# Extra discarded matmuls on the tensor queue around the router logits and the shared expert's result transpose

A Trainium2 kernel in raw Bass, reviewed for correctness before it was run.

## The reference

~~~python
import numpy as np
import jax
import jax.numpy as jnp
def _softmax(x, axis=-1):
    return jax.nn.softmax(x, axis=axis)
def _gelu(x):
    return jax.nn.gelu(x, approximate=True)
def _silu(x):
    return jax.nn.silu(x)
def _sigmoid(x):
    return jax.nn.sigmoid(x)
def _layernorm(x, axis=-1, eps=1e-05):
    m = jnp.mean(x, axis=axis, keepdims=True)
    v = jnp.var(x, axis=axis, keepdims=True)
    return (x - m) / jnp.sqrt(v + eps)
def _scatter_add(tgt, idx, src, axis=0):
    return tgt.at[idx].add(src)
def _segment_sum(src, seg, n):
    return jax.ops.segment_sum(src, seg, n)
kernel_name = 'mk_adaln_d1_jaxref_r8_cb290e'
def setup_inputs(seed: int=0):
    np.random.seed(seed)
    _w = jnp.asarray
    def _L0_attn_setup():
        import jax, jax.numpy as jnp
        import numpy as np
        B, T, DM = (1, 1024, 128)
        DS, DC, EXP = (16, 4, 2)
        DI = DM * EXP
        key = jax.random.key(seed)
        ks = jax.random.split(key, 6)
        sc = lambda k, shape, s: jax.random.normal(k, shape, jnp.float32) * s
        return {'x': jax.random.normal(ks[0], (B, T, DM), jnp.float32), 'W_in': sc(ks[1], (DM, 2 * DI), 0.02), 'conv_w': sc(ks[2], (DI, 1, DC), 0.2), 'conv_b': jnp.zeros((DI,), jnp.float32), 'W_x': sc(ks[3], (DI, 2 * DS + 1), 0.02), 'A_log': jnp.log(jnp.arange(1, DS + 1, dtype=jnp.float32)), 'D': jnp.ones((DI,), jnp.float32), 'W_out': sc(ks[4], (DI, DM), 0.02)}
    _L0_attn_in = _L0_attn_setup()
    def _L0_ffn_setup():
        import jax, jax.numpy as jnp
        import numpy as np
        B, S, D = (4, 256, 128)
        E = 8
        TOPK = 2
        I = 938
        def _swiglu(x, gate_up, down):
            h = jnp.einsum('bsd,fd->bsf', x, gate_up)
            g, u = jnp.split(h, 2, axis=-1)
            return jnp.einsum('bsi,di->bsd', jax.nn.silu(g) * u, down)
        key = jax.random.key(seed)
        ks = jax.random.split(key, 6)
        scale = 1.0 / np.sqrt(D)
        return {'hidden_states': jax.random.normal(ks[0], (B, S, D), dtype=jnp.float32), 'gate_weight': jax.random.normal(ks[1], (E, D), dtype=jnp.float32) * scale, 'shared_gate_up': jax.random.normal(ks[2], (2 * I, D), dtype=jnp.float32) * scale, 'shared_down': jax.random.normal(ks[3], (D, I), dtype=jnp.float32) * (1.0 / np.sqrt(I)), 'experts_gate_up': jax.random.normal(ks[4], (E, 2 * I, D), dtype=jnp.float32) * scale, 'experts_down': jax.random.normal(ks[5], (E, D, I), dtype=jnp.float32) * (1.0 / np.sqrt(I))}
    _L0_ffn_in = _L0_ffn_setup()
    _L0_c = _w((lambda *s: np.random.randn(*s).astype(np.float32) * 0.05)(16, 128))
    _L0_wmod = _w((lambda *s: np.random.randn(*s).astype(np.float32) * 0.05)(128, 6 * 128) * 128 ** (-0.5))
    _d = {'L0_attn_x': _L0_attn_in['x'], 'L0_attn_W_in': _L0_attn_in['W_in'], 'L0_attn_conv_w': _L0_attn_in['conv_w'], 'L0_attn_conv_b': _L0_attn_in['conv_b'], 'L0_attn_W_x': _L0_attn_in['W_x'], 'L0_attn_A_log': _L0_attn_in['A_log'], 'L0_attn_D': _L0_attn_in['D'], 'L0_attn_W_out': _L0_attn_in['W_out'], 'L0_ffn_gate_weight': _L0_ffn_in['gate_weight'], 'L0_ffn_shared_gate_up': _L0_ffn_in['shared_gate_up'], 'L0_ffn_shared_down': _L0_ffn_in['shared_down'], 'L0_ffn_experts_gate_up': _L0_ffn_in['experts_gate_up'], 'L0_ffn_experts_down': _L0_ffn_in['experts_down'], 'L0_c': _L0_c, 'L0_wmod': _L0_wmod}
    _x0 = _d['L0_attn_x']
    _d['L0_attn_x'] = jax.random.normal(jax.random.fold_in(jax.random.key(seed), 1), (16, 256, 128), dtype=_x0.dtype)
    del _x0
    return _d
def reference(L0_attn_x, L0_attn_W_in, L0_attn_conv_w, L0_attn_conv_b, L0_attn_W_x, L0_attn_A_log, L0_attn_D, L0_attn_W_out, L0_ffn_gate_weight, L0_ffn_shared_gate_up, L0_ffn_shared_down, L0_ffn_experts_gate_up, L0_ffn_experts_down, L0_c, L0_wmod):
    def _L0_attn_ref(x, W_in, conv_w, conv_b, W_x, A_log, D, W_out):
        import jax, jax.numpy as jnp
        import numpy as np
        B, T, DM = (1, 1024, 128)
        DS, DC, EXP = (16, 4, 2)
        DI = DM * EXP
        Bq, Tq, _ = x.shape
        xz = x @ W_in
        xc, z = jnp.split(xz, 2, axis=-1)
        xcT = jnp.transpose(xc, (0, 2, 1))
        conv = jax.lax.conv_general_dilated(xcT, conv_w, window_strides=(1,), padding=[(DC - 1, 0)], feature_group_count=DI)
        conv = conv + conv_b[None, :, None]
        xs = jax.nn.silu(jnp.transpose(conv, (0, 2, 1)))
        x_dbl = xs @ W_x
        delta = jax.nn.softplus(x_dbl[..., :1])
        Bp = x_dbl[..., 1:1 + DS]
        Cp = x_dbl[..., 1 + DS:]
        A = -jnp.exp(A_log)
        A_bar = jnp.exp(delta * A)
        B_bar = delta * Bp
        def step(h, inp):
            a_t, b_t, x_t, c_t = inp
            h = a_t[:, None, :] * h + b_t[:, None, :] * x_t[:, :, None]
            y_t = jnp.einsum('bdn,bn->bd', h, c_t)
            return (h, y_t)
        h0 = jnp.zeros((Bq, DI, DS), xs.dtype)
        seq = (jnp.swapaxes(A_bar, 0, 1), jnp.swapaxes(B_bar, 0, 1), jnp.swapaxes(xs, 0, 1), jnp.swapaxes(Cp, 0, 1))
        _, ys = jax.lax.scan(step, h0, seq)
        y = jnp.swapaxes(ys, 0, 1) + D * xs
        y = y * jax.nn.silu(z)
        return y @ W_out
    def _L0_ffn_ref(hidden_states, gate_weight, shared_gate_up, shared_down, experts_gate_up, experts_down):
        import jax, jax.numpy as jnp
        import numpy as np
        B, S, D = (4, 256, 128)
        E = 8
        TOPK = 2
        I = 938
        def _swiglu(x, gate_up, down):
            h = jnp.einsum('bsd,fd->bsf', x, gate_up)
            g, u = jnp.split(h, 2, axis=-1)
            return jnp.einsum('bsi,di->bsd', jax.nn.silu(g) * u, down)
        x = hidden_states
        out = _swiglu(x, shared_gate_up, shared_down)
        logits = jnp.einsum('bsd,ed->bse', x, gate_weight)
        probs = jax.nn.softmax(logits.astype(jnp.float32), axis=-1)
        top_p, sel = jax.lax.top_k(probs, TOPK)
        top_p = top_p / (jnp.sum(top_p, axis=-1, keepdims=True) + 1e-08)
        cw = jnp.sum(top_p[..., None] * jax.nn.one_hot(sel, E, dtype=top_p.dtype), axis=2)
        for e in range(E):
            y = _swiglu(x, experts_gate_up[e], experts_down[e])
            out = out + cw[..., e:e + 1] * y
        return out
    x = L0_attn_x
    mod = (_silu(L0_c) @ L0_wmod).reshape(L0_c.shape[0], 6, 1, -1)
    sa, ca, ga, sb, cb, gb = (mod[:, 0], mod[:, 1], mod[:, 2], mod[:, 3], mod[:, 4], mod[:, 5])
    ga = (2 * (ga >= 0) - 1) * jnp.maximum(jnp.abs(ga), 0.25)
    gb = (2 * (gb >= 0) - 1) * jnp.maximum(jnp.abs(gb), 0.25)
    h = _layernorm(x, axis=-1) * (1 + ca) + sa
    x = x + ga * _L0_attn_ref(h, L0_attn_W_in, L0_attn_conv_w, L0_attn_conv_b, L0_attn_W_x, L0_attn_A_log, L0_attn_D, L0_attn_W_out)
    h = _layernorm(x, axis=-1) * (1 + cb) + sb
    x = x + gb * _L0_ffn_ref(h, L0_ffn_gate_weight, L0_ffn_shared_gate_up, L0_ffn_shared_down, L0_ffn_experts_gate_up, L0_ffn_experts_down)
    return x
_drawn_inputs = setup_inputs
def setup_inputs(seed=0):
    import zlib
    import numpy as np
    out = dict(_drawn_inputs(seed))
    spreads = {'L0_attn_conv_b': (0.0, 0.1), 'L0_attn_D': (1.0, 0.2)}
    factors = {}
    for name, (base, spread) in spreads.items():
        noise = np.random.default_rng([zlib.crc32(name.encode()), seed]).standard_normal(out[name].shape)
        drawn = base * np.exp(spread * noise) if base else spread * noise
        out[name] = jnp.asarray(drawn.astype(out[name].dtype))
    for name, factor in factors.items():
        out[name] = (out[name] * factor).astype(out[name].dtype)
    return out
~~~

## The kernel before

This version passed the check below.

Parts that the change does not touch are left out, as marked.

~~~python
from contextlib import ExitStack
import numpy as np
import concourse.bass as bass
from concourse import mybir
F32 = mybir.dt.float32
F32R = mybir.dt.float32r
I32 = mybir.dt.int32
U32 = mybir.dt.uint32
ALU = mybir.AluOpType
ACT = mybir.ActivationFunctionType
AX = mybir.AxisListType
P = 128
SEQS = 16
SEQ = 256
TOKENS = SEQS * SEQ
CH = TOKENS // P
G = 8
GC = CH // G
GS = SEQS // G
GT = GC * P
DI = 2 * P
NS = 16
XD = 2 * NS + 1
TAPS = 4
BLK = 16
NB = P // BLK
LEVELS = (128, 64, 32, 16)
E = 8
FF = 938
FC = 8
FL = FF - (FC - 1) * P
UP = (FC - 1) * P
MIX = 2 * UP
DOWN = MIX + P
WC = 3 * FC * P
HALF = P // 2
SHORT = 3
TILE = 512
TR = TILE // P
REGION = TOKENS + TILE
ROW = 2 * P + 2
NOWHERE = 4 * TOKENS
SHARED = TOKENS // TILE
MAX_TILES = TOKENS // TILE
EPS = 1e-5
CONST = ("ident", "below7", "above7", "lvl6", "lvl5", "lvl4", "later16", "upto16", "before", "ones")
def constants():
# ... lines 48 to 66 left out
    seg = np.tile(np.arange(GC) > 0, E)[None, :] & (u >= 0)
# ... lines 68 to 76 left out
SMALL = {}
# ... lines 78 to 82 left out
NSMALL = _at
NCONST = 6
def adaln_block(nc, a):
    ctx = ExitStack()
    with ctx:
        def sb(name, shape, dt=F32):
            return ctx.enter_context(nc.sbuf_tensor(name, shape, dt))
        def sem(name):
            return ctx.enter_context(nc.semaphore(name))
        mods_dram = nc.dram_tensor("mods_dram", (SEQS, 4, P), F32, kind="Internal").ap()
        sorted_dram = nc.dram_tensor("sorted_dram", (E * REGION + TILE, ROW), F32, kind="Internal").ap()
        result_dram = nc.dram_tensor("result_dram", (2 * TOKENS, P), F32, kind="Internal").ap()
        mats = sb("mats", [P, len(CONST), P])
        M = {n: mats[:, i, :] for i, n in enumerate(CONST)}
        small = sb("small", [P, NSMALL])
        S = {n: small[:, o:o + k] for n, (o, k) in SMALL.items()}
# ... lines 99 to 105 left out
        gate_w = sb("gate_w", [P, E])
        gate_hi = sb("gate_hi", [P, E], F32R)
        gate_lo = sb("gate_lo", [P, E], F32R)
        c_t = sb("c_t", [P, SEQS])
# ... lines 110 to 117 left out
        X = sb("X", [P, CH, P])
# ... lines 119 to 174 left out
        stage = sb("stage", [P, WC])
        w_hi = [sb(f"w_hi{i}", [P, WC], F32R) for i in range(2)]
        w_lo = [sb(f"w_lo{i}", [P, WC], F32R) for i in range(2)]
        sg = sb("sg", [P, 3, TILE])
# ... lines 179 to 192 left out
        FIRST_ADDS = 6
        PS = ctx.enter_context(nc.psum_tensor("PS", [P, 8, 512], F32))
        NARROW = {"gate": (5,), "up": (6,), "down": 7, "turn": 5}
        WIDE = {"gate": (0, 1, 2), "up": (3, 4, 5), "down": 6, "turn": 7}
        X_BANK = (0, 1, 1, 0)
        COUNTS = PS[:, 1, 0:2 * E]
        LAST_COUNTS = PS[:, 7, 0:2 * E]
        def bank(kind, where, c=0):
            b = where[kind]
            return PS[:, b if isinstance(b, int) else b[c % len(b)], :]
# ... lines 203 to 206 left out
        def product_in(where, c):
            return prod[:, c % 3, :] if where is NARROW else bank("up", where, c)
        names = """passed first_in consts_in x_in x_more c_in setup_mem stage_clear silu_c mods_pe mods_cols mods_rows mods_out a_neg_ready
            tab_in tab_free tab_g_in tab_g_free
# ... lines 211 to 226 left out
        CUT = FC // 2
        NFIRST = 3
        EARLY = 14
        LATE = (CH - GC - EARLY) // 2
        NRAW = 7
        MAX_FIRST = 2 * TOKENS // TILE + E
# ... lines 233 to 370 left out
        def _(pool):
            V = nc.gpsimd
            def split_hi(x, buf):
                pool.wait_ge(s["raw_in"], 16 * NRAW * (x + 1))
                apart(pool)
                V.tensor_tensor(w_hi[buf][:], stage[:], M["ones"][:, 0:1].to_broadcast([P, WC]), ALU.mult).then_inc(
                    s["split_hi"], 1)
            def split_lo(x, buf):
                pool.wait_ge(s["split_hi"], x + 1)
                V.tensor_tensor(w_lo[buf][:], stage[:], w_hi[buf][:].bitcast(F32), ALU.subtract).then_inc(
                    s["split_done"], 1)
            def split_piece(g):
# ... lines 383 to 385 left out
                apart(pool)
                V.tensor_tensor(w_hi[1][:, at], stage[:, at], M["ones"][:, 0:1].to_broadcast([P, n]),
                                ALU.mult).then_inc(s["piece_hi"], 1)
                pool.wait_ge(s["piece_hi"], g)
                V.tensor_tensor(w_lo[1][:, at], stage[:, at], w_hi[1][:, at].bitcast(F32), ALU.subtract).then_inc(
                    s["piece_done"], 1)
            def low(I, c):
# ... lines 393 to 441 left out
                V.tensor_tensor(x, x, gated[:], ALU.add).then_inc(s["gated_free"], 1)
            V.memset(minus_half[:], -0.5)
            V.memset(stage[:, MIX:DOWN], 0.0)
            V.memset(stage[:, DOWN + UP:WC], 0.0).then_inc(s["stage_clear"], 1)
            V.memset(gated[:], 0.0).then_inc(s["gated_free"], 1)
            V.memset(pad[:], 0.0).then_inc(s["setup_mem"], 1)
            V.memset(xcp[:, :, :, 0:TAPS - 1], 0.0)
            pool.wait_ge(s["setup_mem"], 1)
            V.memset(pad[:, :, P + 1:P + 2], float(NOWHERE)).then_inc(s["setup_mem"], 1)
            pool.wait_ge(s["setup_mem"], 2)
            head_root(1, 0, GC)
            pool.wait_ge(s["consts_in"], 16 * NCONST)
            expand_c(0)
            head_root(2, GC, EARLY)
            def body(g, prev, head):
                pairs_by_b(g)
                if not prev:
                    head_root(3, GC + EARLY, LATE)
                    head_root(4, GC + EARLY + LATE, CH - GC - EARLY - LATE)
                if prev and head:
                    split_piece(g)
                if prev:
                    sort_rows(g - 1, 0)
                    sort_rows(g - 1, 1)
                    low(g - 1, 4)
                inverse_root(g)
                if head:
                    expand_c(g + 1)
                if prev:
                    low(g - 1, 5)
                    low(g - 1, 6)
                    low(g - 1, 7)
                    add_shared(g - 1)
            body(0, False, True)
            with pool.Fori(1, G - 1) as g:
                body(g, True, True)
            pool.wait_ge(s["piece_done"], G - 2)
            apart(pool)
            pool.sem_inc(s["split_hi"], 1)
            pool.sem_inc(s["split_done"], 1)
            body(G - 1, True, False)
            sort_rows(G - 1, 0)
            sort_rows(G - 1, 1)
            add_shared(G - 1)
            pool.wait_ge(s["plan_ready"], 1)
            def scatter():
                for r in range(TR):
                    pool.indirect_dma_start(
                        out=result_dram, out_offset=bass.IndirectOffsetOnAxis(
                            ap=aux_d[:, r:r + 1].bitcast(U32), axis=0),
                        in_=y_rows[:, r, :], in_offset=None, bounds_check=2 * TOKENS - 1,
                        oob_is_err=False).then_inc(s["results_out"], 16)
            def results(i):
                pool.wait_ge(s["y_out"], SHARED + 1 + i)
                pool.wait_ge(s["aux_read"], i + 2)
                apart(pool)
                V.tensor_copy(aux_d[:], aux_prev[:]).then_inc(s["aux_moved"], 1)
                pool.wait_ge(s["aux_moved"], i + 1)
                apart(pool)
                scatter()
            def expert(e, buf, more):
                tiles, first = tiles_of(pool, e)
                if more:
                    pool.wait_ge(s["y_bank_done"], SHARED + first)
                    split_hi(e + 2, 1 - buf)
                    split_lo(e + 2, 1 - buf)
                with pool.Fori(0, tiles) as t:
                    results(first + t + 1)
                    gates(first + t + 1)
            def gates(i):
                pool.wait_ge(s["aux_read"], i + 2)
                apart(pool)
                V.tensor_tensor(gw[:], aux_next[:, :, 2:P + 2], aux_next[:, :, 0:1].to_broadcast([P, TR, P]),
                                ALU.mult).then_inc(s["gates_ready"], 1)
            pool.wait_ge(s["gates_ready"], 1)
            apart(pool)
            scatter()
            results(0)
            gates(0)
            with pool.Fori(0, E // 2 - 1) as k:
                expert(2 * k, 1, True)
                expert(2 * k + 1, 0, True)
            expert(E - 2, 1, True)
            def add_half(g):
                pool.wait_ge(s[f"half_in{g}"], 16)
                V.tensor_tensor(tokens_of(g), tokens_of(g), half[g], ALU.add).then_inc(s["half_added"], 1)
            tiles, first = tiles_of(pool, E - 1)
            for g in range(FIRST_ADDS):
                add_half(g)
            with pool.Fori(0, tiles - 1) as t:
                results(first + t + 1)
                gates(first + t + 1)
            for g in range(FIRST_ADDS, G):
                add_half(g)
            results(first + tiles)
        @block.tensor
        def _(pe):
            def mm(out, lhsT, rhs, start=True, stop=True, **k):
                return nc.tensor.matmul(out, lhsT, rhs, start=start, stop=stop, **k)
            def turn(out, src):
                return nc.tensor.transpose(out, src, M["ident"])
            def high_part(out, buf, w0, rh, start):
                mm(out, w_lo[buf][:, w0:w0 + P], rh, start, False)
                mm(out, w_hi[buf][:, w0:w0 + P], rh, False, False)
            def low_part(out, buf, w0, rl, stop):
                return mm(out, w_hi[buf][:, w0:w0 + P], rl, False, stop)
            def gate(buf, I, c, where, low_ready=None):
                out = bank("gate", where, c)
                if where is NARROW:
                    if c == 0:
                        pe.wait_ge(s["y_out"], I)
                    else:
                        pe.wait_ge(s["silu_done"], I * FC + c)
                w0 = part_of(c) * P
                high_part(out, buf, w0, xh[:], True)
                if low_ready is not None:
                    pe.wait_ge(*low_ready)
                low_part(out, buf, w0, xl[:], True).then_inc(s["gate_done"], 1)
            def up(buf, I, c, where):
                out = bank("up", where, c)
                if where is NARROW and c:
                    pe.wait_ge(s["prod_done"], I * FC + c)
                w0 = UP + part_of(c) * P
                high_part(out, buf, w0, xh[:], True)
                low_part(out, buf, w0, xl[:], True).then_inc(s["up_done"], 1)
            def gate_up(buf, I, c, where, low_ready=None):
                if c != SHORT:
                    gate(buf, I, c, where, low_ready)
                up(buf, I, c, where)
            def down(buf, I, c, where):
                pe.wait_ge(s["ah_ready"], I * FC + c + 1)
                out, w0 = bank("down", where), DOWN + part_of(c) * P
                if c != SHORT:
                    high_part(out, buf, w0, ah[:, c % 3, :], c == 0)
                if where is WIDE:
                    pe.wait_ge(s["al_ready"], I * FC + c + 1 - (FC - CUT) * (G - 1))
                elif c < CUT:
                    pe.wait_ge(s["al_ready"], I * CUT + c + 1)
                else:
                    pe.wait_ge(s["al_late"], I * (FC - CUT) + c - CUT + 1)
                if c != SHORT:
                    last = low_part(out, buf, w0, al[:, c % 3, :], c == FC - 1)
                else:
                    mm(out, w_lo[buf][:, w0:w0 + P], ah[:, c % 3, :], False, False)
                    last = mm(out, w_hi[buf][:, w0:w0 + P], ah[:, c % 3, :], False, False)
                if c == FC - 1:
                    last.then_inc(s["y_bank_done"], 1)
                elif c < FC - 3:
                    last.then_inc(s["down_done"], 1)
            def turn_result(I, where):
                pe.wait_ge(s["y_sb_ready"], I + 1)
                out = bank("turn", where)
                for r in range(TR):
                    last = turn(out[:, r * P:(r + 1) * P], y_sb[:, r * P:(r + 1) * P])
                last.then_inc(s["yt_done"], 1)
            def turn_x(g, first, tailed):
                pe.wait_ge(s["nx_ready"], g + 1)
                if not first:
                    pe.wait_ge(s["sz_ready"], 2 * g)
                if tailed:
                    pe.wait_ge(s["xl_ready"], g - 1)
                for j in range(GC):
                    last = turn(PS[:, 0, j * P:(j + 1) * P], nx_a[:, j, :])
                last.then_inc(s["nxT_done"], 1)
            def project_in(g, m, tailed):
                if m == 1 and tailed:
                    pe.wait_ge(s["counts_read"], g - 1)
                if m == 0:
                    pe.wait_ge(s["hT_ready"], g + 1)
                elif m > 1:
                    pe.wait_ge(s["tap_ready"], 2 * g + 4 - m)
                mm(PS[:, X_BANK[m], :], w_in[:, m, :], hT[:]).then_inc(s["xz_done"], 1)
            def project_x(g):
                pe.wait_ge(s["xs_ready"], 2 * g + 2)
                for j in range(GC):
                    for h in range(2):
                        last = mm(PS[:, 2, j * XD:(j + 1) * XD], xsT[:, h, j * P:(j + 1) * P], w_x[:, h, :],
                                  h == 0, h == 1)
                last.then_inc(s["dbc_done"], 1)
            def turn_xs(g, first):
                if not first:
                    pe.wait_ge(s["y_ready"], 2 * g)
                for j in range(GC):
                    for h in range(2):
                        c0 = (j % 2) * DI + h * P
                        last = turn(PS[:, 3 + j // 2, c0:c0 + P], xsT[:, h, j * P:(j + 1) * P])
                    if j % 2:
                        last.then_inc(s["xst_done"], 1)
            def gather_c(g):
                pe.wait_ge(s["cexp_ready"], g + 1)
                pe.wait_ge(s["xst_ready"], 2 * g + 2)
                for k in range(2):
                    mm(PS[:, 3 + k, :], M["upto16"], c_exp[:, 2 * k:2 * k + 2].rearrange("p j a n -> p (j a n)")
                       ).then_inc(s["cg_done"], 1)
            def keep_warm(n):
                for _ in range(n):
                    mm(PS[0:E, 2, 512 - P:512], gate_hi[:], xh[:, 0:P])
            def sum_spans(g, filled=False):
                if filled:
                    keep_warm(10)
                pe.wait_ge(s["delta_ready"], g + 1)
                out = PS[:, 2, 256:256 + 4 * GC].rearrange("p (l j) -> p l j", l=4)
                mm(out[:, 0, 0::2], M["below7"], delta[:, 0::2])
                mm(out[:, 0, 1::2], M["above7"], delta[:, 1::2])
                for k, n in enumerate(("lvl6", "lvl5", "lvl4")):
                    mm(out[:, k + 1, :], M[n], delta[:])
                mm(PS[:, 2, 320:320 + GC * BLK], M["later16"], dl_upto[:].rearrange("p j a -> p (j a)")).then_inc(
                    s["spans_done"], 1)
            def turn_factors(g):
                pe.wait_ge(s["pq_ready"], g + 1)
                pe.wait_ge(s["cg_used"], 2 * g + 2)
                for k in range(2):
                    for j in range(GC):
                        last = turn(PS[:, 3 + k, j * P:(j + 1) * P], pq[:, k, j, :])
                    last.then_inc(s["pqT_done"], 1)
            def weigh(g):
                pe.wait_ge(s["pqT_ready"], 2 * g + 2)
                for q in range(GS):
                    mm(PS[:, 2, q * P:(q + 1) * P], pqT[0:NS, 1, 2 * q, :], pqT[0:NS, 0, 2 * q + 1, :])
                for j in range(GC):
                    last = mm(PS[:, 3, j * P:(j + 1) * P], pqT[:, 1, j, :], pqT[:, 0, j, :])
                last.then_inc(s["m_done"], 1)
            def mix(g, h):
                if h == 0:
                    pe.wait_ge(s["mT_ready"], g + 1)
                    pe.wait_ge(s["mo_ready"], g + 1)
                for q in range(GS):
                    o = PS[:, 3 + h, q * SEQ:(q + 1) * SEQ]
                    mm(o, xs_tok[:, 2 * q, h * P:(h + 1) * P], mT[:, q, 0:2, :].rearrange("p k t -> p (k t)"))
                    last = mm(o[:, P:SEQ], xs_tok[:, 2 * q + 1, h * P:(h + 1) * P], mT[:, q, 2, :], False, True,
                              skip_group_check=True)
                last.then_inc(s["y_done"], 1)
            def project_out(g, more):
                pe.wait_ge(s["y_ready"], 2 * g + 2)
                if more:
                    pe.wait_ge(s["sz_ready"], 2 * g + 3)
                for j in range(GC):
                    for h in range(2):
                        last = mm(PS[:, 1, j * P:(j + 1) * P], yT[:, h, j * P:(j + 1) * P], w_out[:, h, :],
                                  h == 0, h == 1)
                last.then_inc(s["o_done"], 1)
            def turn_h2(g, more):
                pe.wait_ge(s["h2_ready"], g + 1)
                if more:
                    pe.wait_ge(s["sz_ready"], 2 * g + 4)
                for j in range(GC):
                    last = turn(PS[:, 0, j * P:(j + 1) * P], h2[:, 0, j, 0:P])
                last.then_inc(s["h2T_done"], 1)
            def route(g):
                pe.wait_ge(s["xh_ready"], g + 1)
                pe.wait_ge(s["xl_ready"], g + 1)
                for j in range(GC):
                    o = PS[:, 1, j * E:(j + 1) * E]
                    mm(o, xl[:, j * P:(j + 1) * P], gate_hi[:], True, False)
                    mm(o, xh[:, j * P:(j + 1) * P], gate_lo[:], False, False)
                    last = mm(o, xh[:, j * P:(j + 1) * P], gate_hi[:], False, True)
                last.then_inc(s["logits_done"], 1)
            def count_picks(g, counts):
                pe.wait_ge(s["picked_ready"], g + 1)
                mm(counts[:, 0:E], M["before"], ranks[:, :, GC - 1])
                mm(counts[:, E:2 * E], M["ones"], ranks[:, :, GC - 1]).then_inc(s["counts_done"], 1)
            pe.wait_ge(s["c_in"], 32)
            pe.wait_ge(s["silu_c"], 1)
            mm(PS[:, 2, 0:SEQS], stage[:, 0:P], sc_t[:])
            mm(PS[:, 2, SEQS:2 * SEQS], stage[:, P:2 * P], sc_t[:])
            mm(PS[0:SEQS, 6, :], sc_t[:], stage[:, 2 * P:6 * P]).then_inc(s["mods_pe"], 1)
            pe.wait_ge(s["first_in"], 16 * NFIRST)
            turn_x(0, True, False)
            for m in range(4):
                project_in(0, m, False)
            pe.wait_ge(s["consts_in"], 16 * NCONST)
            project_x(0)
            turn_xs(0, True)
            sum_spans(0)
            gather_c(0)
            def body(g, prev, head):
                if prev:
                    route(g - 1)
                if head:
                    turn_x(g + 1, False, prev)
                if prev:
                    gate(0, g - 1, 0, NARROW)
                    up(0, g - 1, 0, NARROW)
                    gate(0, g - 1, 1, NARROW)
                    up(0, g - 1, 1, NARROW)
                turn_factors(g)
                if prev:
                    gate(0, g - 1, 2, NARROW)
                if head:
                    project_in(g + 1, 0, prev)
                weigh(g)
                if prev:
                    up(0, g - 1, 2, NARROW)
                    count_picks(g - 1, COUNTS)
                    up(0, g - 1, 3, NARROW)
                mix(g, 0)
                if prev:
                    gate(0, g - 1, 4, NARROW)
                if head:
                    project_in(g + 1, 1, prev)
                mix(g, 1)
                if prev:
                    gate(0, g - 1, 5, NARROW)
                if head:
                    project_in(g + 1, 2, prev)
                if prev:
                    down(0, g - 1, 0, NARROW)
                if head:
                    project_in(g + 1, 3, prev)
                if prev:
                    up(0, g - 1, 4, NARROW)
                    gate(0, g - 1, 6, NARROW)
                project_out(g, head)
                if prev:
                    gate(0, g - 1, 7, NARROW)
                    down(0, g - 1, 1, NARROW)
                    up(0, g - 1, 5, NARROW)
                if head:
                    project_x(g + 1)
                if prev:
                    down(0, g - 1, 2, NARROW)
                if head:
                    turn_xs(g + 1, False)
                if prev:
                    down(0, g - 1, 3, NARROW)
                    down(0, g - 1, 4, NARROW)
                    up(0, g - 1, 6, NARROW)
                if head:
                    sum_spans(g + 1, prev)
                if prev:
                    up(0, g - 1, 7, NARROW)
                    down(0, g - 1, 5, NARROW)
                turn_h2(g, head)
                if head:
                    gather_c(g + 1)
                if prev:
                    down(0, g - 1, 6, NARROW)
                    down(0, g - 1, 7, NARROW)
                    turn_result(g - 1, NARROW)
            body(0, False, True)
            pe.wait_ge(s["split_done"], 1)
            apart(pe)
            with pe.Fori(1, G - 1) as g:
                body(g, True, True)
            body(G - 1, True, False)
            route(G - 1)
            for c in range(FC + 2):
                if c == 1:
                    pe.wait_ge(s["lg_ready"], G)
                if c == 2:
                    pe.wait_ge(s["y_out"], G - 1)
                if c < FC:
                    gate_up(0, G - 1, c, WIDE)
                if c == 2:
                    count_picks(G - 1, LAST_COUNTS)
                if c >= 2:
                    down(0, G - 1, c - 2, WIDE)
            pe.wait_ge(s["counts_read"], G)
            turn_result(G - 1, WIDE)
            def turn_tile(i):
                pe.wait_ge(s["tile_in"], 16 * (i + 1))
                for r in range(TR):
                    last = turn(PS[:, 7, r * P:(r + 1) * P], xin[:, r, 0:P])
                last.then_inc(s["xt_done"], 1)
            pe.wait_ge(s["plan_ready"], 1)
            pe.wait_ge(s["y_out"], SHARED)
            turn_tile(0)
            def tile_body(buf, i):
                I = SHARED + i
                pe.wait_ge(s["rh_ready"], i + 1)
                for c in range(FC):
                    if c >= 3:
                        pe.wait_ge(s["al_ready"], I * FC + c - 2 - (FC - CUT) * (G - 1))
                    gate_up(buf, I, c, WIDE, (s["rl_ready"], i + 1) if c == 0 else None)
                    if c == 1:
                        turn_result(I - 1, WIDE)
                    if c >= 3:
                        down(buf, I, c - 3, WIDE)
                pe.wait_ge(s["y_out"], I + 1)
                down(buf, I, FC - 3, WIDE)
                turn_tile(i + 1)
                down(buf, I, FC - 2, WIDE)
                down(buf, I, FC - 1, WIDE)
            pe.wait_ge(s["word_ready"], 1)
            digits = pe.value_load(word[0:1, 0:1], min_val=0, max_val=MAX_TILES ** E - 1)
            bits = MAX_TILES.bit_length() - 1
            left = pe.alloc_register("tiles_left")
            here = pe.alloc_register("tiles_here")
            done = pe.alloc_register("tiles_done")
            pe.reg_mov(left, digits)
            pe.reg_mov(done, 0)
            for e in range(E):
                pe.reg_alu(here, left, MAX_TILES - 1, ALU.bitwise_and)
                pe.reg_add(here, here, 1)
                tiles = pe.snap(here, min_val=1, max_val=MAX_TILES)
                first = pe.snap(done, min_val=0, max_val=MAX_FIRST)
                pe.wait_ge(s["split_done"], e + 2)
                apart(pe)
                with pe.Fori(0, tiles) as t:
                    tile_body((e + 1) % 2, first + t)
                pe.reg_add(done, done, here)
                pe.reg_alu(left, left, bits, ALU.logical_shift_right)
            count = pe.snap(done, min_val=1, max_val=MAX_FIRST)
            pe.wait_ge(s["rl_ready"], count + 1)
            turn_result(SHARED + count - 1, WIDE)
        @block.scalar
        def _(act):
            A = nc.scalar
            def silu(I, c, where):
                if c != SHORT:
                    act.wait_ge(s["gate_done"], I * (FC - 1) + c + (c < SHORT))
                    dst, src = sg[:, c % 3, :], bank("gate", where, c)
                else:
                    act.wait_ge(s["up_done"], I * FC + c + 1)
                    dst, src = sg[0:FL, c % 3, :], bank("up", where, c)[HALF:HALF + FL, :]
                if where is NARROW and c >= 3:
                    act.wait_ge(s["prod_done"], I * FC + c - 2)
                A.activation(dst, src, ACT.Silu).then_inc(s["silu_done"], 1)
            def high(I, c, where):
                act.wait_ge(s["prod_done"], I * FC + c + 1)
                if c >= 3:
                    act.wait_ge(s["down_done"], I * (FC - 3) + c - 2)
                n = rows_of(c)
                A.copy(ah[0:n, c % 3, :], product_in(where, c)[0:n, :]).then_inc(s["ah_ready"], 1)
            def keep_result(I, where):
                act.wait_ge(s["y_bank_done"], I + 1)
                A.copy(y_sb[:], bank("down", where)).then_inc(s["y_sb_ready"], 1)
            def modulate(g):
                act.wait_ge(s["nxT_done"], g + 1)
                for q in range(GS):
                    last = A.activation(hT[:, q * SEQ:(q + 1) * SEQ], PS[:, 0, q * SEQ:(q + 1) * SEQ],
                                        ACT.Identity, bias=shift_a[:, bass.ds(g * GS + q, 1)],
                                        scale=scale_a[:, bass.ds(g * GS + q, 1)])
                last.then_inc(s["hT_ready"], 1)
            def last_tap(g, h):
                act.wait_ge(s["xz_done"], 4 * g + h + 1)
                src = PS[:, X_BANK[h], :]
                A.copy(xcp[:, h, :, TAPS - 1:], src.rearrange("p (q t) -> p q t", q=GS))
                A.activation(acc[:, h, :], src, ACT.Identity, bias=cols[:, h, TAPS:TAPS + 1],
                             scale=cols[:, h, TAPS - 1:TAPS]).then_inc(s["tap_ready"], 1)
            def silu_z(g, h, first=False):
                act.wait_ge(s["xz_done"], 4 * g + h + 3)
                if not first:
                    act.wait_ge(s["y_ready"], 2 * g)
                A.activation(sz[:, h, :], PS[:, X_BANK[2 + h], :], ACT.Silu).then_inc(s["sz_ready"], 1)
            def silu_x(g, h, first=False):
                act.wait_ge(s["conv_done"], 2 * g + h + 1)
                if not first:
                    act.wait_ge(s["y_ready"], 2 * g)
                A.activation(xsT[:, h, :], acc[:, h, :], ACT.Silu).then_inc(s["xs_ready"], 1)
            def softplus(g):
                act.wait_ge(s["nabs_ready"], g + 1)
                A.activation(sp1[:], sp0[:], ACT.Exp).then_inc(s["exp1_done"], 1)
                act.wait_ge(s["exp1_done"], g + 1)
                A.activation(sp2[:], sp1[:], ACT.Ln, bias=1.0).then_inc(s["soft_ready"], 1)
            def keep_xs(g):
                for k in range(2):
                    act.wait_ge(s["xst_done"], 2 * g + k + 1)
                    A.copy(xs_tok[:, 2 * k:2 * k + 2, :].rearrange("p j d -> p (j d)"), PS[:, 3 + k, :]).then_inc(
                        s["xst_ready"], 1)
            def level_decays(g):
                act.wait_ge(s["levels_in"], g + 1)
                A.activation(lev[:], lev[:], ACT.Exp).then_inc(s["levels_exp"], 1)
            def pair_decays(g):
                for k in range(2):
                    act.wait_ge(s["pairs_in"], 2 * g + k + 1)
                    v = pair[:, 2 * k:2 * k + 2].rearrange("p j a n -> p (j a n)")
                    A.activation(v, v, ACT.Exp).then_inc(s["pairs_exp"], 1)
            def keep_factors(g):
                for k in range(2):
                    act.wait_ge(s["pqT_done"], 2 * g + k + 1)
                    A.copy(pqT[:, k].rearrange("p j t -> p (j t)"), PS[:, 3 + k, :]).then_inc(s["pqT_ready"], 1)
            def keep_next(g):
                act.wait_ge(s["m_done"], g + 1)
                A.copy(mT[:, :, 1, :], PS[:, 2, 0:GS * P].rearrange("p (q t) -> p q t", q=GS)).then_inc(
                    s["mo_ready"], 1)
            def keep_h2(g, first):
                act.wait_ge(s["h2T_done"], g + 1)
                if not first:
                    act.wait_ge(s["up_done"], FC * g)
                A.copy(xh[:], PS[:, 0, :]).then_inc(s["xh_ready"], 1)
            def copy_h2(g):
                act.wait_ge(s["h2_ready"], g + 1)
                A.copy(h2[:, 1, :, 0:P], h2[:, 0, :, 0:P]).then_inc(s["h2_both"], 1)
            def head_norm(g, seen):
                act.wait_ge(s["shift_a"], seen)
                for j in range(GC):
                    c = bass.ds(g * GC + j, 1)
                    last = A.activation(nx_a[:, j, :], X[:, c, :].rearrange("p o d -> p (o d)"), ACT.Identity,
                                        bias=shift_n[:, c], scale=rstd_a[:, c])
                last.then_inc(s["nx_ready"], 1)
            def tail_norm(g):
                act.wait_ge(s["shift_b"], g + 1)
                for j in range(GC):
# ... lines 936 to 944 left out
            def split_high():
                act.wait_ge(s["raw_in"], 16 * NRAW)
                A.copy(w_hi[0][:], stage[:]).then_inc(s["split_hi"], 1)
            act.wait_ge(s["c_in"], 32)
            A.activation(sc_t[:], c_t[:], ACT.Silu).then_inc(s["silu_c"], 1)
# ... lines 950 to 1064 left out
        def _(dve):
            V = nc.vector
            PER_BODY = 39
# ... lines 1068 to 1088 left out
            def product(I, c, where):
# ... lines 1090 to 1095 left out
                n = rows_of(c)
                V.tensor_tensor(product_in(where, c)[0:n, :], bank("up", where, c)[0:n, :], sg[0:n, c % 3, :],
                                ALU.mult).then_inc(s["prod_done"], 1)
            def low(I, c, where):
# ... lines 1100 to 1208 left out
            def split_low(k):
                n = WC // 3
                at = slice(k * n, (k + 1) * n)
                if k == 0:
                    dve.wait_ge(s["split_hi"], 1)
                last = V.tensor_tensor(w_lo[0][:, at], stage[:, at], w_hi[0][:, at].bitcast(F32), ALU.subtract)
                if k == 2:
                    last.then_inc(s["split_done"], 1)
# ... lines 1217 to 1269 left out
            def gate_shared(g, where):
# ... lines 1271 to 1274 left out
                V.tensor_tensor(gated[:].rearrange("p (q k d) -> p q k d", q=GS, k=2),
                                bank("turn", where).rearrange("p (q k d) -> p q k d", q=GS, k=2),
                                bc(tab_g[:].unsqueeze(2), seq), ALU.mult).then_inc(s["y_out"], 1)
                dve.wait_ge(s["y_out"], g + 1)
# ... lines 1279 to 1300 left out
            V.tensor_copy(base[:], S["region"])
            link(V.tensor_copy(gate_hi[:], gate_w[:]))
            link(V.tensor_tensor(gate_lo[:], gate_w[:], gate_hi[:].bitcast(F32), ALU.subtract))
            V.memset(gw[:], 0.0)
            V.memset(y_rows[:], 0.0)
# ... lines 1306 to 1447 left out
def kernel(L0_attn_x, L0_attn_W_in, L0_attn_conv_w, L0_attn_conv_b, L0_attn_W_x, L0_attn_A_log, L0_attn_D,
# ... lines 1449 to 1471 left out
    aps = {k: nc.dram_tensor("in_" + k, v.shape, mybir.dt.from_np(v.dtype), kind="ExternalInput").ap()
           for k, v in arrays.items()}
    aps["out"] = nc.dram_tensor("out", (TOKENS, P), F32, kind="ExternalOutput").ap()
# ... lines 1475 to 1478 left out
~~~

## The change

The tensor engine pauses at two points of every pipelined group: before the router logits, and before the shared expert's result is transposed. A new helper, `keep_busy`, issues small float32r matmuls of `gate_hi` against a resident slice of `w_hi[0]`, so that the array stays active and its clock is less likely to fall back. The products go to eight partitions and 128 columns of a PSUM bank that is free at that moment, and nobody reads them. No semaphore is added or moved.

~~~diff
--- before.py
+++ after.py
@@ -593,8 +593,11 @@
                 out = bank("turn", where)
                 for r in range(TR):
                     last = turn(out[:, r * P:(r + 1) * P], y_sb[:, r * P:(r + 1) * P])
                 last.then_inc(s["yt_done"], 1)
+            def keep_busy(n, out):
+                for _ in range(n):
+                    mm(out, gate_hi[:], w_hi[0][:, 0:P])
             def turn_x(g, first, tailed):
                 pe.wait_ge(s["nx_ready"], g + 1)
                 if not first:
                     pe.wait_ge(s["sz_ready"], 2 * g)
@@ -689,8 +692,9 @@
                 last.then_inc(s["h2T_done"], 1)
             def route(g):
                 pe.wait_ge(s["xh_ready"], g + 1)
                 pe.wait_ge(s["xl_ready"], g + 1)
+                keep_busy(5, PS[0:E, 1, 512 - P:512])
                 for j in range(GC):
                     o = PS[:, 1, j * E:(j + 1) * E]
                     mm(o, xl[:, j * P:(j + 1) * P], gate_hi[:], True, False)
                     mm(o, xh[:, j * P:(j + 1) * P], gate_lo[:], False, False)
@@ -776,8 +780,9 @@
                     gather_c(g + 1)
                 if prev:
                     down(0, g - 1, 6, NARROW)
                     down(0, g - 1, 7, NARROW)
+                    keep_busy(6, bank("turn", NARROW)[0:E, 512 - P:512])
                     turn_result(g - 1, NARROW)
             body(0, False, True)
             pe.wait_ge(s["split_done"], 1)
             apart(pe)
~~~

## The check

The check is the build for the chip, then a run in the instruction-level simulator with its race detector on. The run must end, and the outputs must be finite and agree with the reference within bounds. The ways it can end:

A. it passes
B. a data race: two accesses to the same memory (SBUF, PSUM or DRAM) that nothing orders, a PSUM bank conflict among them
C. a semaphore race: a wait that different increments can meet, or an increment or clear that is not ordered with a wait and can change what the wait sees
D. deadlock or hang: instructions wait on each other for ever, whether the build finds the cycle, the simulator stops, or the run times out
E. NaN or inf turns up in an output or on the way
F. wrong values: finite, but they differ from the reference by more than the check allows
G. a read of memory that was never written or still holds another tile's data, or an access out of bounds
H. the build refuses the kernel: no space, an operand or instruction that the hardware rules do not allow, or a check of the builder such as low-precision accumulation
I. the chip stops the program with an error

## The review, before the run

**Bank 1, `keep_busy(5, PS[0:E, 1, 512 - P:512])` in `route`.**
- This place deserves the least trust. The logits touch only columns 0 to 31, while the new writes land in columns 384 to 511, which hold chunk 3 of `project_out`.
- The writes come after both waits, `xh_ready >= g + 1` and `xl_ready >= g + 1`. `xh` is copied from `h2T`, which `turn_h2` makes after `h2_ready`. `h2` is the normalised residual of all four chunks, so bank 1 must have been fully consumed.
- That consumer is in a part not shown. The dependence of `h2` on the attention output nevertheless forces the order for column 511 as much as for column 0.
- Earlier tenants of bank 1 are closed before `project_out`. `project_in` m=2 waits for the taps. `project_out` waits `sz_ready >= 2g+3`. The counts are covered by `counts_read` before the next m=1 projection.
- For the last group, `route(G - 1)` still precedes the WIDE gate c=1 in bank 1, and that gate waits `lg_ready`.

**Bank 5, `keep_busy(6, bank("turn", NARROW)...)`.**
- "gate" and "turn" share bank 5 in NARROW. The last reader is ACT's `silu(I, 7)`.
- The new matmuls follow `down(0, g - 1, 7)`, which waits `ah_ready >= I*8 + 8`. `high(I, 7)` produces that after `prod_done >= I*8 + 8`, and product 7 consumes silu 7. The read of bank 5 is over.
- The matmuls run before the `y_sb_ready` wait, but `keep_result` reads bank 7, so there is no collision.
- The previous `gate_shared` read of bank 5 was closed by gate c=0's wait on `y_out >= I`.
- `turn_result` then rewrites all 512 columns before `yt_done`, so nothing from the filler survives.

**Accumulation bits.**
- Each filler matmul uses the defaults `start=True, stop=True`. The Trainium skill's PSUM page says such a start clears the written bits of the whole bank in the quadrants touched, so an open group in bank 1 or 5 would be damaged.
- None is open. In bank 1 the logit groups start afterwards with their own start flag. In bank 5 the gate group ended with `low_part(..., True)`. The open `down` group lives in bank 7 and has just ended.
- The transposes already overwrite a bank whose bits the gate matmuls left set.

**`w_hi[0]` as moving operand.**
- `split_high` on ACT writes it once, and the split's end raises `split_done`. PE waits `split_done >= 1` before the loop over g=1..6. `body(0, False, True)` calls neither `route` nor the tail filler.
- The next writer is Pool's `split_hi(2, 0)` inside `expert(0, 1, True)`, after `y_bank_done >= SHARED + 0 = 8`. The eighth increment is the last `down` of I=7 on PE, issued after `route(7)` and every filler.
- The piecewise splits during the groups go to `w_hi[1]`, never to `w_hi[0]`.

**`gate_hi`.** DVE writes it in setup. The first logit matmul already read it behind the same two waits, so its ordering does not change.

**Shapes and dtypes.** The stationary operand is [128, 8] F32R, the moving one [128, 128] F32R and the output [8, 128] fp32. These match `keep_warm`, which already builds. Bank 5 columns 384 to 511 stay within one bank. Both operands are written as F32R.

**Uninitialised data or NaN.** Columns 0 to 127 of `w_hi[0]` come from the full `A.copy(w_hi[0][:], stage[:])` after `raw_in`. The products are finite, and nothing reads them.

**Semaphores and deadlock.** `keep_busy` neither increments nor waits. Each later count keeps its value on each trip, and PE's order of signalled instructions is unchanged. Eleven extra matmuls per group only lengthen the queue, and no other engine waits on them.

**Numerics.** No live value is touched.

Chances: A 94%, B 2%, C 0.5%, D 0.5%, E 0.5%, F 1%, G 0.5%, H 0.5%, I 0.5%.
Forecast: A.

## The result

The version passed the check.

## An earlier try

An earlier version of this change failed with a data race:

~~~text
PsumBankConflict: PSUM bank conflict (core 0): PE WRITE(PS) and the earlier DVE READ(PS) both use PSUM bank 2, partitions 0-31, and nothing orders them: the earlier instruction is DVE instruction #248 and engine PE is only synchronized with DVE instructions through #245. Two engines may not access one 2048-byte PSUM bank within the same 32-partition quadrant at the same time, reads included and whether or not their bytes overlap (here partitions 0-127 on DVE and 0-7 on PE): the bank is one single-ported RAM per partition and the hardware does not arbitrate. On trn2 the NEFF runs to completion and NRT reports TRAINIUM_NC_ERROR_TYPE_PSUM_COLLISION (NRT_EXEC_COMPLETED_WITH_ERR, code 1004), a colliding read can return corrupted data and a colliding Activation or DVE write is mostly dropped; measured for every pairing of a PE write, an Activation read or write and a DVE read or write in one block, clean across quadrants and across banks. Order the two with a semaphore wait, or put them on different banks. (neuron-cc's scheduler fences such pairs, in a pass concourse does not run; Tile serializes the accesses to each PSUM bank.)
[cut]
~~~

From that version to this one:

~~~diff
--- before.py
+++ after.py
@@ -588,21 +588,21 @@
                     last.then_inc(s["y_bank_done"], 1)
                 elif c < FC - 3:
                     last.then_inc(s["down_done"], 1)
             def turn_result(I, where):
                 pe.wait_ge(s["y_sb_ready"], I + 1)
                 out = bank("turn", where)
                 for r in range(TR):
                     last = turn(out[:, r * P:(r + 1) * P], y_sb[:, r * P:(r + 1) * P])
                 last.then_inc(s["yt_done"], 1)
-            def keep_busy(n):
+            def keep_busy(n, out):
                 for _ in range(n):
-                    mm(PS[0:E, 2, 512 - P:512], gate_hi[:], w_hi[0][:, 0:P])
+                    mm(out, gate_hi[:], w_hi[0][:, 0:P])
             def turn_x(g, first, tailed):
                 pe.wait_ge(s["nx_ready"], g + 1)
                 if not first:
                     pe.wait_ge(s["sz_ready"], 2 * g)
                 if tailed:
                     pe.wait_ge(s["xl_ready"], g - 1)
                 for j in range(GC):
                     last = turn(PS[:, 0, j * P:(j + 1) * P], nx_a[:, j, :])
                 last.then_inc(s["nxT_done"], 1)
@@ -687,18 +687,19 @@
                 pe.wait_ge(s["h2_ready"], g + 1)
                 if more:
                     pe.wait_ge(s["sz_ready"], 2 * g + 4)
                 for j in range(GC):
                     last = turn(PS[:, 0, j * P:(j + 1) * P], h2[:, 0, j, 0:P])
                 last.then_inc(s["h2T_done"], 1)
             def route(g):
                 pe.wait_ge(s["xh_ready"], g + 1)
                 pe.wait_ge(s["xl_ready"], g + 1)
+                keep_busy(5, PS[0:E, 1, 512 - P:512])
                 for j in range(GC):
                     o = PS[:, 1, j * E:(j + 1) * E]
                     mm(o, xl[:, j * P:(j + 1) * P], gate_hi[:], True, False)
                     mm(o, xh[:, j * P:(j + 1) * P], gate_lo[:], False, False)
                     last = mm(o, xh[:, j * P:(j + 1) * P], gate_hi[:], False, True)
                 last.then_inc(s["logits_done"], 1)
             def count_picks(g, counts):
                 pe.wait_ge(s["picked_ready"], g + 1)
                 mm(counts[:, 0:E], M["before"], ranks[:, :, GC - 1])
@@ -714,19 +715,18 @@
                 project_in(0, m, False)
             pe.wait_ge(s["consts_in"], 16 * NCONST)
             project_x(0)
             turn_xs(0, True)
             sum_spans(0)
             gather_c(0)
             def body(g, prev, head):
                 if prev:
                     route(g - 1)
-                    keep_busy(5)
                 if head:
                     turn_x(g + 1, False, prev)
                 if prev:
                     gate(0, g - 1, 0, NARROW)
                     up(0, g - 1, 0, NARROW)
                     gate(0, g - 1, 1, NARROW)
                     up(0, g - 1, 1, NARROW)
                 turn_factors(g)
                 if prev:
@@ -775,19 +775,19 @@
                 if prev:
                     up(0, g - 1, 7, NARROW)
                     down(0, g - 1, 5, NARROW)
                 turn_h2(g, head)
                 if head:
                     gather_c(g + 1)
                 if prev:
                     down(0, g - 1, 6, NARROW)
                     down(0, g - 1, 7, NARROW)
-                    keep_busy(6)
+                    keep_busy(6, bank("turn", NARROW)[0:E, 512 - P:512])
                     turn_result(g - 1, NARROW)
             body(0, False, True)
             pe.wait_ge(s["split_done"], 1)
             apart(pe)
             with pe.Fori(1, G - 1) as g:
                 body(g, True, True)
             body(G - 1, True, False)
             route(G - 1)
             for c in range(FC + 2):
~~~

## Which parts matter

Each of these was run through the same check:

- the change without its part at lines 693 to 693 (from `for j in range(GC):`) of the kernel before: passed the check
- the change without its part at lines 780 to 780 (from `turn_result(g - 1, NARROW)`) of the kernel before: passed the check

## Why

The change adds writes to PSUM and reads of two resident tiles. It adds no semaphore, so safety depends on where each filler stands in the tensor queue and on the bank it writes.

**Before the logits, bank 1.** The fillers stand after `pe.wait_ge(s["xl_ready"], g + 1)` and directly before the logit matmuls, with no wait between. The logits write `PS[:, 1, j * E:(j + 1) * E]` on all 128 partitions. Conflicts are judged by bank and 32-partition quadrant, so whatever made bank 1 free for the logits in the earlier kernel also makes it free for the fillers on partitions 0-7. The producer of `h2_ready` is left out, but the argument about the conflict does not need it. The logits write columns 0 to 31, so they do not show that columns 384 to 511, chunk 3 of `project_out`, are no longer needed. That rests on `h2` being computed from that chunk, as the review says, and on no later read in the lines left out. Readers of the logits, also left out, have to come after `logits_done`, raised after the fillers in the same queue.

**Before the result transpose, bank 5.** In NARROW, "gate" and "turn" are both bank 5. The fillers precede `pe.wait_ge(s["y_sb_ready"], I + 1)`, so that wait cannot protect them. They follow `down(0, g - 1, 7, NARROW)`, which waits for `ah_ready` at 8I + 8. `high(I, 7)` raises that count on ACT after `prod_done` reaches 8I + 8, and product 7 uses the result of silu 7, the last reader of bank 5. The wait inside `product` is in lines left out. The previous group's DVE read of bank 5 is closed by gate chunk 0's wait on `y_out`. The concurrent `keep_result` reads bank 7.

**Accumulation state.** Every filler starts and stops its own group. No group is open in bank 1 or bank 5 at those points; `down` accumulates in bank 7. The transposes then rewrite all 512 columns of bank 5.

**Operands.** `w_hi[0]` is complete before `pe.wait_ge(s["split_done"], 1)`. Its next writer, `split_hi(2, 0)`, waits for `y_bank_done` at 8, raised by a `down` that follows every filler in the tensor queue. The first fillers read `gate_hi` behind the same two waits as the logits, and the second ones read it later in the same body.

**The slip that breaks it.** The earlier try sent both fillers to bank 2, columns 384-511. With GC = 4, the spans in bank 2 end at column 320 + 64 = 384 and the `project_x` output at 132, so the fillers touched none of those columns. The check still refused it: a DVE read of bank 2 was instruction #248 and PE was synchronized only through #245. Apart from the tail filler of the last body, both filler sites lie between `sum_spans` and the wait on `pq_ready` in `turn_factors` that precedes the next use of bank 2. `keep_warm` writes the same columns of bank 2 and passes, but it stands elsewhere in the queue.

The second slip avoided is position. The earlier try placed `keep_busy(5)` after `route(g - 1)`. In bank 1 at that place, it could meet the reads of the logits that `logits_done` had just released. That form was not run.

**What the runs decide.** The full change passes, and so does each version with one filler left out, so each filler site is clean by itself. The conflict message does not say which of the two sites it hit, nor whether the DVE read was of the projection or of the spans. Whether the fillers save any time was not run.

## On a chip

No chip run is shown. The Trainium skill's PSUM page says a collision on one bank and quadrant ends with status 1004 and can corrupt reads, and the simulator checks that same rule, so no conflict is expected on a chip. Whether eleven short matmuls hold the array clock up is supported by nothing shown.

## The review in hindsight

The forecast was right. The deciding step was the bank 5 trace: the review noticed that the fillers "run before the `y_sb_ready` wait" and looked for an earlier order, finding it in the `ah_ready` wait of `down` chunk 7. It also checked the bits, the next writer of `w_hi[0]` and the last `route(G - 1)`.

For bank 1 it went through `h2` and a consumer it marked as not shown. For the conflict alone a shorter proof was in the printed code: the logit matmuls write the same bank, on all quadrants, immediately after the fillers and behind the same two waits. That settles the conflict from the pass of the earlier kernel. The road through `h2` was still needed to show that the old contents of columns 384 to 511, which the logits do not write, had been used.

One small inaccuracy is "Eleven extra matmuls per group". The tail filler runs for seven of the eight groups, so the last group has only five. Nothing depends on that count.

## What to carry to other kernels

When filler matmuls are added, pick the bank that the next real instruction in the same queue writes, and put the filler behind the same waits; what orders that write then orders the filler in the quadrants that the write touches. Check as well that the filler's columns hold nothing still to be read, and that no accumulation group is open in that bank and quadrant, since each filler starts its own group. Where the filler must stand before that instruction's wait, find an earlier wait that covers the bank's last reader. Disjoint columns do not help, because two engines conflict by bank and 32-partition quadrant. An existing filler in a bank shows that bank to be free only at its own place in the queue.
